# A change to a kernel

A Trainium2 kernel in raw Bass for eight cores. Each change is traced through the code before it is run; then its result is given, and at the end why.

## The inputs

From the reference program:

~~~python
kernel_name = 'mk_macaron_d1_jaxref_1024_be56a3'
def setup_inputs(seed: int = 0):
    np.random.seed(seed)
    _w = jnp.asarray
    def _L0_attn_setup():
        import jax, jax.numpy as jnp
        import numpy as np
        EMBED_DIM = 1024
        key = jax.random.key(seed)
        ks = jax.random.split(key, 9)
        s = 1.0 / np.sqrt(EMBED_DIM)
        d = EMBED_DIM
        return {'x': jax.random.normal(ks[0], (4, 2048, d), dtype=jnp.float32), 'Wq': jax.random.normal(ks[1], (d, d), dtype=jnp.float32) * s, 'bq': jnp.zeros((d,), dtype=jnp.float32), 'Wk': jax.random.normal(ks[2], (d, d), dtype=jnp.float32) * s, 'bk': jnp.zeros((d,), dtype=jnp.float32), 'Wv': jax.random.normal(ks[3], (d, d), dtype=jnp.float32) * s, 'bv': jnp.zeros((d,), dtype=jnp.float32), 'Wo': jax.random.normal(ks[4], (d, d), dtype=jnp.float32) * s, 'bo': jnp.zeros((d,), dtype=jnp.float32)}
    _L0_attn_in = _L0_attn_setup()
    def _L0_ffn_setup():
        import jax, jax.numpy as jnp
        import numpy as np
        B, S, D_MODEL, D_HIDDEN = (4, 2048, 1024, 4096)
        def act_quant(x):
            scale = 127.0 / jnp.clip(jnp.max(jnp.abs(x), axis=-1, keepdims=True), 1e-05)
            return jnp.clip(jnp.round(x * scale), -128, 127) / scale
        def weight_quant(w):
            scale = 1.0 / jnp.clip(jnp.mean(jnp.abs(w)), 1e-05)
            return jnp.clip(jnp.round(w * scale), -1, 1) / scale
        def bit_linear(x, w):
            xq = x + jax.lax.stop_gradient(act_quant(x) - x)
            wq = w + jax.lax.stop_gradient(weight_quant(w) - w)
            return jnp.einsum('bsd,hd->bsh', xq, wq)
        def depthwise_conv1d(x_bcl, w, b):
            y = jax.lax.conv_general_dilated(x_bcl, w, window_strides=(1,), padding=[(1, 1)], dimension_numbers=('NCH', 'OIH', 'NCH'), feature_group_count=x_bcl.shape[1])
            return y + b[None, :, None]
        key = jax.random.key(seed)
        ks = jax.random.split(key, 5)
        lim1 = 1.0 / np.sqrt(D_MODEL)
        lim2 = 1.0 / np.sqrt(D_HIDDEN)
        limc = 1.0 / np.sqrt(3.0)
        return {'x': jax.random.normal(ks[0], (B, S, D_MODEL), dtype=jnp.float32), 'w1': jax.random.uniform(ks[1], (D_HIDDEN, D_MODEL), jnp.float32, -lim1, lim1), 'conv_w': jax.random.uniform(ks[2], (D_HIDDEN, 1, 3), jnp.float32, -limc, limc), 'conv_b': jax.random.uniform(ks[3], (D_HIDDEN,), jnp.float32, -limc, limc), 'w2': jax.random.uniform(ks[4], (D_MODEL, D_HIDDEN), jnp.float32, -lim2, lim2)}
    _L0_ffn_in = _L0_ffn_setup()
    _d = {
        "L0_attn_x": _L0_attn_in["x"],
        "L0_attn_Wq": _L0_attn_in["Wq"],
        "L0_attn_bq": _L0_attn_in["bq"],
        "L0_attn_Wk": _L0_attn_in["Wk"],
        "L0_attn_bk": _L0_attn_in["bk"],
        "L0_attn_Wv": _L0_attn_in["Wv"],
        "L0_attn_bv": _L0_attn_in["bv"],
        "L0_attn_Wo": _L0_attn_in["Wo"],
        "L0_attn_bo": _L0_attn_in["bo"],
        "L0_ffn_w1": _L0_ffn_in["w1"],
        "L0_ffn_conv_w": _L0_ffn_in["conv_w"],
        "L0_ffn_conv_b": _L0_ffn_in["conv_b"],
        "L0_ffn_w2": _L0_ffn_in["w2"],
    }
    _x0 = _d["L0_attn_x"]
    _d["L0_attn_x"] = jax.random.normal(jax.random.fold_in(jax.random.key(seed), 1), (16, 2048, 1024), dtype=_x0.dtype)
    del _x0
    return _d
~~~

## The kernel

This version passes the check below. Parts that the changes do not touch are left out, as marked.

~~~python
import math
import dataclasses
import numpy as np
import ml_dtypes
import concourse.bass as bass
import concourse.mybir as mybir
from concourse.bass_utils import run_bass_kernel_spmd
F32 = mybir.dt.float32
BF16 = mybir.dt.bfloat16
ALU = mybir.AluOpType
ACT = mybir.ActivationFunctionType
AX = mybir.AxisListType
M1 = 12582912.0
M2 = 6755399441055744.0
S, D, H, NSEQ, TG = 2048, 1024, 4096, 2, 512
NT = S * NSEQ
NDC, NHC, NKC, NKG = D // 128, H // 128, S // 128, S // 512
NG, GPS, TPG = NT // TG, S // TG, TG // 128
NE = 2 * (GPS - 1) * NSEQ
NM, NK2, NY, LAG = 3, 20, 36, 14
# ... lines 21 to 24 left out
        self.sem = nc.alloc_semaphore(name)
# ... lines 26 to 29 left out
    def after(self, *key):
        self.n += 1
        self.now[key] = self.n
        return self.sem, 1
    def after_dma(self, *key):
        self.n += 16
        self.now[key] = self.n
        return self.sem, 16
    def also(self, *key):
        self.now[key] = self.n
    def at(self, *key):
        return self.sem, 1 if self.known is None else self.known[key]
    def so_far(self):
        return self.sem, self.n
# ... lines 44 to 47 left out
    def wait_ge(self, sem, value):
        if value > self.seen.get(id(sem), 0):
            self.e.wait_ge(sem, value)
            self.seen[id(sem)] = value
# ... lines 52 to 57 left out
        self.top = 0
        self.uid = 0
    def take(self, name, cols, dtype):
        n = cols * (4 if dtype == F32 else 2)
        n = (n + 63) // 64 * 64
        assert self.top + n <= self.size, (name, self.top, n, self.size)
        self.uid += 1
        t = self.nc.alloc_sbuf_tensor_at(f'c{self.uid}_{name}', [128, cols], dtype,
                                         offset=self.addr + self.top)
        self.top += n
        return t.ap()
# ... lines 69 to 106 left out
def before_in_tmp(pair):
    return max((m for m in range(max(0, pair - 6), pair) if not on_vector(m) and m % 2 == pair % 2), default=None)
# ... lines 109 to 114 stand in the diff
ON_ACT = (3, 7, 11, 15)
SUM_W2 = {2: 7, 5: 0, 7: 1, 9: 2, 11: 3, 13: 4, 15: 5, 16: 6}
def build(known):
# ... lines 118 to 121 left out
    d_x = dram('x_in', [NT, D], F32, 'ExternalInput')
# ... lines 123 to 130 left out
    d_out = dram('out', [NT, D], F32, 'ExternalOutput')
    d_x1 = dram('x1d', [NT, D], F32)
    d_x2 = dram('x2d', [NT, D], F32)
# ... lines 134 to 137 left out
    pma = [nc.alloc_psum_tensor(f'pma{i}', [128, 1024], F32).ap() for i in range(2)]
    po = nc.alloc_psum_tensor('po', [128, 1024], F32).ap()
    pmx = nc.alloc_psum_tensor('pmx', [128, 512], F32).ap()
    pst = nc.alloc_psum_tensor('pst', [128, 512], F32).ap()
# ... lines 142 to 144 left out
    ptk = pst.bitcast(BF16)
    sb = Sbuf(nc)
    ident = sb.take('ident', 128, BF16)
    onesr = sb.take('onesr', 128, F32)
    onesc = sb.take('onesc', 1, F32)
    magic = sb.take('magic', 1, F32)
# ... lines 151 to 159 left out
        sb.top = floor
# ... lines 161 to 172 left out
    f_sq = sb.take('F_sq', D, F32)
    f_k1tm = f_sq.bitcast(BF16)[:, 0:D]
    f_xe = sb.take('F_xe', D, F32)
    f_abs = [f_xe[:, i * TG:(i + 1) * TG] for i in range(2)]
    k1e_at = sb.top
    f_k1e = sb.take('F_k1e', NDC * NE, BF16)
    f_g1e = sb.take('F_g1e', NE, F32)
    f_ln = sb.take('F_ln', 48, F32)
# ... lines 181 to 193 left out
        return place[:, n % 2 * 2048:(n % 2 + 1) * 2048]
    sb.top = ffn_end
# ... lines 196 to 207 stand in the diff
    a_m = [over(16 * i, 'a_m' + 'hl'[i], NDC * D, BF16) for i in range(2)]
    a_vo = [over(32 + 16 * i, 'a_vo' + 'hl'[i], NDC * D, BF16) for i in range(2)]
    p_acc = [over(4 * i, f'p_acc{i}', D, F32) for i in range(2)]
    r_P = [over(4 * i, 'r_P' + 'hl'[i], S, BF16) for i in range(2)]
    r_PT = [over(8 + 4 * i, 'r_PT' + 'hl'[i], S, BF16) for i in range(2)]
    r_x = [over(16 + 4 * i, f'r_x{i}', D, F32) for i in range(2)]
# ... lines 214 to 228 left out
    def signal(name):
        return Sig(nc, name, known)
    ld_const, ld_m2 = signal('ld_const'), signal('ld_m2')
    ld_w1 = [signal(f'ld_w1_{n}') for n in range(16)]
    ld_w2 = [signal(f'ld_w2_{n}') for n in range(8)]
    st_m1 = [signal(f'st_m1_{i}') for i in range(NM)]
    st_m2 = signal('st_m2')
    ld_m1 = [signal(f'ld_m1_{i}') for i in range(NM)]
    ld_x = [signal(f'ld_x{i}') for i in range(2)]
    ld_r, ld_e = signal('ld_r'), signal('ld_e')
    ld_b, ld_mv = signal('ld_b'), signal('ld_mv')
# ... lines 240 to 245 stand in the diff
    st_mv = signal('st_mv')
    st_q = [signal('st_q0'), signal('st_q1')]
    sum_done, wtr_done = signal('sum_done'), signal('wtr_done')
    mm1_done, mm2_done = signal('mm1_done'), signal('mm2_done')
    prod_done, at_tr = signal('prod_done'), signal('at_tr')
    v_done, q_done = signal('v_done'), signal('q_done')
# ... lines 252 to 280 stand in the diff
                if i < 6:
                    q.wait_ge(*act_done.at(run, 'sq', n, i - 2))
                else:
# ... lines 284 to 289 stand in the diff
            if c >= NM:
                q.wait_ge(*mm1_done.at(run, 2 * (c - NM) + 1))
# ... lines 292 to 309 stand in the diff
            if run == 0 and G == 0:
                weight_transfers(q, m1_pair)
            if p + 1 < NG:
# ... lines 313 to 320 left out
                if t == 15:
# ... lines 322 to 327 stand in the diff
            if G >= 0 and G % 2 and G // 2 + NM < NG * NHC // 2:
                m1_pair(G // 2 + NM)
# ... lines 330 to 333 left out
            if quad(G) and quad(G)[2] == 1:
                g, a, _ = quad(G)
                n = 4 * g + a
                if n:
                    q.wait_ge(*pool_done.at(run, 'out', n - 1))
                q.e.dma_start(out=f_xr, in_=src[n * 128:(n + 1) * 128, :]).then_inc(*ld_r.after_dma(run, n))
            if quad(G - 2) and quad(G - 2)[2] == 7:
                g, a, _ = quad(G - 2)
# ... lines 342 to 347 stand in the diff
        q.wait_ge(*st_out.at(run, n))
    def weight_transfers(q, m1_pair):
        def w2_piece(t):
            place = q_place[W2_PLACE[t]]
            q.e.dma_start(out=place, in_=d_w['w2'][t * 128:(t + 1) * 128, :]).then_inc(*ld_w2[t].after_dma('w2'))
# ... lines 353 to 393 left out
    def key_loads(q, s):
# ... lines 395 to 404 left out
        for hl in range(2):
            q.e.dma_start(out=a_vo[hl], in_=d_vo[hl]).then_inc(*ld_vo.after_dma(s))
        for i in range(2, 4):
            key_load(q, s, i)
        q.wait_ge(*pv_done.at(s - 1, NKC - 1))
        q.wait_ge(*st_x[(NKC - 1) % 2].at('a', s - 1, NKC - 1))
        q.wait_ge(*st_x[(NKC - 2) % 2].at('a', s - 1, NKC - 2))
        for hl in range(2):
# ... lines 413 to 419 stand in the diff
                q.wait_ge(*v_done.at(s, NKC - 1))
                q.wait_ge(*st_mv.at('m'))
            if i % 4 == 0:
                for n in (2, 3):
                    q.wait_ge(*st_q[n % 2].at(s, i + n))
            if i >= 2:
# ... lines 426 to 458 stand in the diff
                weight_matmuls(q)
            if 0 <= p < NG:
                g, j = p, t
                if j == 0:
                    q.wait_ge(*act_done.at(run, 'k1', g, 3))
                    q.wait_ge(*pool_done.at(run, 'edges', g))
# ... lines 465 to 467 left out
                for h in range(2):
                    for dc in range(NDC):
                        ins = q.e.matmul(pma[G % 2][:, 255 + 257 * h:512 + 257 * h],
# ... lines 471 to 474 left out
            if 1 <= p <= NG:
                if t == 2:
# ... lines 477 to 480 left out
                    for a in range(TPG):
                        ins = q.e.transpose(pst[:, a * 128:(a + 1) * 128], mx[:, a * 128:(a + 1) * 128], identf)
                    ins.then_inc(*ffn_tr.after(run, 'mx', p - 1))
                if t == 3:
                    q.wait_ge(*vec_done.at(run, 's2', p - 1))
# ... lines 486 to 494 stand in the diff
                        q.wait_ge(*act_done.at(run, 'g1e'))
                    q.wait_ge(*vec_done.at(run, 'g1', n))
                    for a in range(TPG):
                        ins = spread(pst[:, a * 128:(a + 1) * 128], f_ln[:, 36 + a:37 + a], 128)
                    ins.then_inc(*ffn_tr.after(run, 'g1', n))
                if t in (14, 16, 18, 20):
# ... lines 501 to 503 left out
                    for dc in range(NDC):
                        ins = q.e.transpose(ptk[:, dc * 128:(dc + 1) * 128], f_k1tm[:, dc * 128:(dc + 1) * 128], ident)
                    ins.then_inc(*ffn_tr.after(run, 'k1', n, i))
            if quad(G):
# ... lines 508 to 513 left out
                for j in range(4 * k, 4 * k + 4):
                    pair = g * NHC + a // 2 * 16 + j // 2
                    q.wait_ge(*(vec_done if on_vector(pair) else act_done).at(run, 'k2', pair))
                    for e in range(2):
                        lo = k2_at(g, j, a // 2) + a % 2 * 128
                        ins = q.e.matmul(po[:, e * 512:(e + 1) * 512].rearrange('p (c n) -> p c n', c=4),
                                         f_k2[:, lo:lo + 128], blocks(f_m2T, 4 * e * H + j * 128, H, 4, 128),
                                         start=j == 0, stop=j == NHC - 1)
                ins.then_inc(*mm2_done.after(run, G))
            if run == 0 and G in P_HIGH[0:NDC]:
# ... lines 524 to 529 stand in the diff
            q.e.matmul(po[:, 0:1], onesc.to_broadcast([128, 128]), q_acc, start=True, stop=True
                       ).then_inc(*sum_done.after(w))
            for n in range(16):
# ... lines 533 to 537 left out
                for c in range(16):
                    ins = q.e.transpose(q_ptr[n % 2][:, c * 128:(c + 1) * 128], q_mq[n % 2][:, c * 128:(c + 1) * 128],
# ... lines 540 to 599 left out
        for dc in range(NDC):
# ... lines 601 to 616 left out
    def key_matmuls(q, s):
# ... lines 618 to 631 left out
        def queries(n):
# ... lines 633 to 637 left out
            for dc in range(NDC):
                ins = three(q, psc[2 + n % 2], cols(a_m, dc * D + c * 128, 128),
# ... lines 640 to 643 left out
        for i in range(NKC):
# ... lines 645 to 647 left out
            if i >= 4:
                for n in range(2 * i - 8, 2 * i - 6):
# ... lines 650 to 656 stand in the diff
            elif g == 0:
                q.wait_ge(*vec_done.at('l V', s, NKC - 2))
            elif g >= 2:
                q.wait_ge(*vec_done.at('l Q', s, 4 * NDC - 4 + g))
            for dc in range(NDC):
                ins = three(q, psc[g], cols(r_q[i % 2], dc * 128, 128), cols(a_K, dc * S + g * 512, 512),
                            dc == 0, dc == NDC - 1)
            ins.then_inc(*sc_done.after(s, i, g))
# ... lines 665 to 670 stand in the diff
            else:
                q.wait_ge(*(vec_done if n % 2 else act_done).at('l T', s, NKC - 1, n))
            for c in range(8):
                lo = half * 1024 + c * 128
                ins = q.e.transpose(ptr[n % 2][:, c * 128:(c + 1) * 128], r_P[hl][:, lo:lo + 128], ident)
            ins.then_inc(*at_tr.after('r', s, n))
        def values(i):
            q.wait_ge(*act_done.at('r T', s, 4 * i + 2))
# ... lines 679 to 684 stand in the diff
            ins.then_inc(*pv_done.after(s, i))
        for i in range(NKC + 1):
            if i < NKC:
                q.wait_ge(*ld_q[i % 2].at(s, i))
            for g in range(NKG):
                if i < NKC:
                    scores(i, g)
                if i:
                    if g == 0:
                        transposes(i - 1, 0)
# ... lines 695 to 700 stand in the diff
                values(i - 1)
    def vector_program(q):
        v = q.e
        def own():
            q.wait_ge(*vec_done.so_far())
        q.wait_ge(*ld_const.at('all'))
# ... lines 707 to 712 left out
        v.tensor_scalar(kap, kap, M2, M2, ALU.add, ALU.subtract).then_inc(*vec_done.after())
        own()
# ... lines 715 to 727 stand in the diff
                       ).then_inc(*vec_done.after(w, 'red', n))
    def weight_vectors(q):
        v = q.e
        def scale(w, last):
            q.wait_ge(*act_done.at(w, 'red', last))
            q.wait_ge(*vec_done.so_far())
# ... lines 734 to 780 left out
    def ffn_vectors(q, run):
        v = q.e
        def ln(n):
# ... lines 784 to 795 stand in the diff
            v.tensor_tensor(col(24), col(16), col(20), ALU.mult).then_inc(*vec_done.after())
            q.wait_ge(*vec_done.so_far())
# ... lines 798 to 815 stand in the diff
            n = p + 1
            if run == 0 and p < 0 and t % 2 == 0 and t // 2 < 16 - len(ON_ACT):
                weight_sum(q, 'w1', next(summed))
# ... lines 819 to 850 left out
            if n < NG:
                if t in (1, 3, 7, 9):
                    i = (1, 3, 7, 9).index(t)
                    q.wait_ge(*act_done.at(run, 'sum', n, i))
                    v.tensor_scalar(f_ln[:, i:i + 1], f_ln[:, i:i + 1], -1.0 / D, None, ALU.mult
                                    ).then_inc(*vec_done.after(run, 'mean', n, i))
                if t in (2, 4, 8, 10):
                    i = (2, 4, 8, 10).index(t)
                    q.wait_ge(*act_done.at(run, 'sq', n, i))
                    v.reduce_max(f_ln[:, 8 + i:9 + i], f_sq, AX.X).then_inc(*vec_done.after(run, 'sqmax', n, i))
                if t == 10:
# ... lines 862 to 871 stand in the diff
            if 0 <= p < NG:
                y = y_tile(p, t)
                q.wait_ge(*act_done.at(run, 'tap', G))
                v.scalar_tensor_tensor(y, two(pma[G % 2][:, 256:768]), convc[1][:, t:t + 1], y, ALU.mult, ALU.add
# ... lines 876 to 879 left out
            if quantised(G) and on_vector(pair_of(G)):
# ... lines 881 to 883 left out
                v.tensor_tensor(y, y, s2, ALU.mult).then_inc(*vec_done.after(run, 'scaled', pair))
                q.wait_ge(*mm2_done.at(run, k2_free(pair)))
# ... lines 886 to 891 stand in the diff
                split_low(q, P_HIGH.index(G - 1))
            if run == 0 and G - 3 in P_HIGH[0:NDC]:
                m = P_HIGH.index(G - 3)
                n = 2 * m + 1
                q.wait_ge(*at_tr.at(n))
# ... lines 897 to 950 left out
        dc, h = divmod(n % (2 * NDC), 2)
# ... lines 952 to 969 left out
        v.scalar_tensor_tensor(x, x, 1.0, a_ub, ALU.mult, ALU.mult, accum_out=st[:, 6:7]
                               ).then_inc(*vec_done.after())
# ... lines 972 to 976 left out
    def key_vectors(q, s):
# ... lines 978 to 984 left out
        for i in range(NKC):
# ... lines 986 to 990 left out
            v.tensor_tensor(a_V[1][:, i * D:(i + 1) * D], v_bank(i), a_V[0][:, i * D:(i + 1) * D], ALU.subtract
                            ).then_inc(*vec_done.after('l V', s, i))
            if i >= 4:
                for n in range(2 * i - 8, 2 * i - 6):
# ... lines 995 to 1001 stand in the diff
            for g in range(NKG):
                q.wait_ge(*sc_done.at(s, i, g))
                v.reduce_max(st[:, g:g + 1], psc[g], AX.X).then_inc(*vec_done.after())
            q.wait_ge(*vec_done.so_far())
            v.reduce_max(st[:, 4:5], st[:, 0:4], AX.X).then_inc(*vec_done.after())
            q.wait_ge(*vec_done.so_far())
# ... lines 1008 to 1040 left out
        for i in range(NKC + 1):
# ... lines 1042 to 1046 left out
                split(i)
            if s + 1 < NSEQ and i >= NKC - 1:
# ... lines 1049 to 1054 stand in the diff
        a = q.e
        for n in range(16):
# ... lines 1057 to 1085 stand in the diff
            if run == 0 and p < 0 and t in (4, 11, 17, 23):
                weight_abs(q, 'w1', ON_ACT[(4, 11, 17, 23).index(t)])
# ... lines 1088 to 1104 left out
            if quantised(G - 1):
                g, h, m = quantised(G - 1)
                pair = g * NHC + h * 16 + m
                if not on_vector(pair):
# ... lines 1109 to 1111 left out
                    a.activation(f_k2[:, pair % NK2 * 512:(pair % NK2 + 1) * 512], f_tmp[pair % 2], ACT.Identity,
                                 bias=nmagic).then_inc(*act_done.after(run, 'k2', pair))
            if n < NG:
                if t in (0, 2, 6, 8):
# ... lines 1116 to 1122 stand in the diff
                    i = (1, 3, 7, 9).index(t)
                    q.wait_ge(*vec_done.at(run, 'mean', n, i))
                    a.activation(f_sq, f_x[i % 2], ACT.Square, bias=f_ln[:, i:i + 1], accum_out=f_ln[:, 4 + i:5 + i]
                                 ).then_inc(*act_done.after(run, 'sq', n, i))
# ... lines 1127 to 1132 stand in the diff
                        q.wait_ge(*vec_done.at(run, 'hs', NHC * (n - 1) - 1))
                    a.activation(f_g1bc[n % 2][:, 1:1 + TG], pst, ACT.Copy).then_inc(*act_done.after(run, 'g1bc', n))
                if t in (14, 16, 18, 20):
                    i = (t - 14) // 2
                    q.wait_ge(*ffn_tr.at(run, 'k1', n, i))
# ... lines 1138 to 1145 left out
            if quad(G) and quad(G)[2] == 7:
                g, i, _ = quad(G)
                m = 4 * g + i
                q.wait_ge(*mm2_done.at(run, G))
                if m:
                    q.wait_ge(*st_out.at(run, m - 1))
                else:
                    q.wait_ge(*pool_done.at(run, 'k1e'))
                for h in range(2):
                    a.activation(f_out[:, h * 512:(h + 1) * 512], po[:, h * 512:(h + 1) * 512], ACT.Copy,
                                 scale=f_f[g % 2][:, i:i + 1]).then_inc(*act_done.after(run, 'out', m))
# ... lines 1157 to 1162 stand in the diff
                m = P_HIGH.index(G - 3)
                n = 2 * m
                q.wait_ge(*at_tr.at(n))
                a.activation(blocks(p_w['o'][0], m * 128, D, NDC, 128), eight(ptr[0]), ACT.Copy
                             ).then_inc(*act_done.after('p T', n))
# ... lines 1168 to 1172 left out
        q.e.activation(q_junk, half_piece(w, n), ACT.Abs, accum_out=q_red[w][:, n:n + 1]
                       ).then_inc(*act_done.after(w, 'red', n))
# ... lines 1175 to 1191 left out
        hi, _ = split_to(m)
# ... lines 1193 to 1228 left out
        dc, h = divmod(n % (2 * NDC), 2)
        hi, _ = cols(a_m if n >= 2 * NDC else a_vo, dc * D + h * 512, 512)
# ... lines 1231 to 1238 left out
        a.activation(l_junk, x, ACT.Copy, accum_out=st[:, 0:1]).then_inc(*act_done.after('l sum', s, i))
        q.wait_ge(*vec_done.at('l mean', s, i))
        a.activation(l_junk, x, ACT.Square, bias=st[:, 1:2], accum_out=st[:, 2:3]
                     ).then_inc(*act_done.after('l sq', s, i))
# ... lines 1243 to 1252 left out
    def key_scalars(q, s):
# ... lines 1254 to 1271 left out
        for i in range(NKC):
# ... lines 1273 to 1277 left out
            a.activation(a_V[0][:, i * D:(i + 1) * D], v_bank(i), ACT.Copy).then_inc(*act_done.after('l V', s, i))
            if i >= 4:
                for n in range(2 * i - 8, 2 * i - 6):
# ... lines 1281 to 1287 stand in the diff
            q.wait_ge(*at_tr.at('r', s, n))
            if i:
                q.wait_ge(*pv_done.at(s, i - 1))
            lo = b % 2 * 1024
            a.activation(r_PT[b // 2][:, lo:lo + 1024], ptr[n % 2], ACT.Copy).then_inc(*act_done.after('r T', s, n))
        for i in range(NKC + 1):
            if i:
                transposed(i - 1, 0)
                transposed(i - 1, 2)
            if i < NKC:
                st = r_st[i % 2]
                q.wait_ge(*vec_done.at('bias', s, i))
                if i >= 2:
                    q.wait_ge(*vec_done.at('r lo', s, i - 2))
                else:
                    q.wait_ge(*st_mv.at('m'))
                for g in range(NKG):
                    a.activation(r_e[i % 2][:, g * 512:(g + 1) * 512], psc[g], ACT.Exp, bias=st[:, 6:7], scale=SC,
                                 accum_out=st[:, 8 + g:9 + g]).then_inc(*act_done.after('exp', s, i, g))
            if s + 1 < NSEQ and i >= NKC - 1:
# ... lines 1308 to 1336 stand in the diff
            if quantised(G) and not on_vector(pair_of(G)):
# ... lines 1338 to 1343 left out
                v.tensor_tensor(two(tmp), y, s2, ALU.mult).then_inc(*pool_done.after(run, 'scaled', pair))
# ... lines 1345 to 1350 stand in the diff
                    q.wait_ge(*ld_x[i % 2].at(run, n, 4 + i))
                    q.wait_ge(*vec_done.at(run, 'c9', n))
                    x = f_x[i % 2]
                    v.tensor_scalar(x, x, f_ln[:, i:i + 1], f_ln[:, 32 + i:33 + i], ALU.add, ALU.mult
                                    ).then_inc(*pool_done.after(run, 'xk', n, i))
                if t == 22:
# ... lines 1357 to 1361 left out
                    for side, c in ((0, 0), (1, W1 - 1)):
                        k, b = edge(n, side), f_k1[n % 2]
                        to, g1 = blocks(b, c, W1, NDC, 1), f_g1bc[n % 2][:, c:c + 1]
# ... lines 1365 to 1367 left out
                        else:
                            v.tensor_copy(to, blocks(f_k1e, k, NE, NDC, 1)).then_inc(*pool_done.after())
                            v.tensor_copy(g1, f_g1e[:, k:k + 1]).then_inc(*pool_done.after())
                    pool_done.also(run, 'edges', n)
            if quad(G - 1) and quad(G - 1)[2] == 7:
                g, i, _ = quad(G - 1)
                m = 4 * g + i
# ... lines 1375 to 1380 stand in the diff
        block.vector(lambda e: vector_program(Queue(e)))
        block.scalar(lambda e: scalar_program(Queue(e)))
        block.gpsimd(lambda e: pool_program(Queue(e)))
    return nc, {s.name: s.now for s in signals}
def build_core():
    _, known = build({})
# ... lines 1387 to 1426 left out
~~~

## The check

Each version is built for the chip and then run in the instruction-level simulator with its race detector on. The run must end, and the outputs must be finite and agree with the reference within bounds. A version can fail by a data race, a semaphore race, a deadlock, NaN or inf, wrong values, a read of memory that it has not written, or a refusal by the build. The simulator fills memory that was never written with NaN and refuses most reads of bytes that still belong to an earlier tile. The race detector takes semaphore waits and drains, with what follows from them, as order. Queue order serves between TensorE's matmuls and transposes, except in the row-tile case below; on another engine it does not order a compute instruction's write after an earlier compute instruction's read, whatever the distance. It also counts as data races, when nothing orders them, two engines on one PSUM bank and 32-partition quadrant, reads included; two matmuls from different row tiles of one tiling mode into one bank and quadrant; and two Pool instructions in which different Q7 cores both read or both write the same 16 partitions, the cores being counted from each operand's start partition. A wait on an engine's compute instruction covers its earlier compute instructions. Most reads of SBUF or PSUM bytes last written under another tensor's name are refused, padding included.

## Change 1, to the kernel above

~~~diff
--- before.py
+++ after.py
@@ -109,6 +109,9 @@
 DRAIN = NHC * NG
 P_LOAD = [DRAIN + 1] * 2 + [DRAIN + 7 + 4 * m for m in range(6)] + [DRAIN + 36, DRAIN + 37] + [DRAIN + 38] * 2 + [None] * 20
 P_HIGH = [DRAIN + 5 + 4 * m for m in range(8)] + [DRAIN + 38 + m for m in range(4)]
+SP_STEPS = {5: 3, 7: 2, 9: 3, 11: 2, 15: 1}
+ROW_STEPS = {4: 3, 6: 2, 8: 3, 10: 2, 12: 1, 14: 1, 16: 9}
+PE_STEPS = {4: 1, 6: 2, 8: 2, 10: 2, 12: 2}
 KEY_AT = 24
 W1_PLACE = (4, 5, 1, 6, 2, 7, 3, 0)
 W2_PLACE = (4, 5, 1, 6, 2, 7, 3, 8)
@@ -196,12 +199,14 @@
     a_c = sb.take('a_c', NDC, F32)
     a_s0 = sb.take('a_s0', 1, F32)
     a_r = sb.take('a_r', NKC, F32)
+    r_st = [sb.take(f'r_st{i}', 16, F32) for i in range(2)]
+    f_le = sb.take('F_le', 48, F32)
+    sb.top -= 192
     p_b = {w: sb.take(f'p_b{w}', NDC, F32) for w in 'qkv'}
     p_bs = [sb.take(f'p_bs{hl}', NDC, BF16) for hl in 'hl']
     p_bb = sb.take('p_bb', NDC + 1, F32)
     sb.top = k1e_at
     l_st = [sb.take(f'l_st{i}', 8, F32) for i in range(2)]
-    r_st = [sb.take(f'r_st{i}', 16, F32) for i in range(2)]
     def over(kb, name, n, dtype):
         sb.top = floor + kb * 1024
         return sb.take(name, n, dtype)
@@ -240,6 +245,7 @@
     ld_p = [signal(f'ld_p{i}') for i in range(4)]
     ld_q = [signal('ld_q0'), signal('ld_q1')]
     ld_l = [signal('ld_l0'), signal('ld_l1')]
+    ld_rx = [signal('ld_rx0'), signal('ld_rx1')]
     ld_vo = signal('ld_vo')
     st_x = [signal(f'st_x{i}') for i in range(2)]
     st_out = signal('st_out')
@@ -252,29 +258,25 @@
     sc_done, pv_done = signal('sc_done'), signal('pv_done')
     ffn_tr = signal('ffn_tr')
     vec_done, act_done, pool_done = signal('vec_done'), signal('act_done'), signal('pool_done')
-    bar = signal('bar')
-    signals = [ld_const, *ld_w1, *ld_w2, *st_m1, st_m2, ld_m2, *ld_m1, *ld_x, ld_r, ld_e, ld_b, ld_mv, *ld_p, *ld_q, *ld_l, ld_vo, *st_x, st_out, st_mv, *st_q,
+    signals = [ld_const, *ld_w1, *ld_w2, *st_m1, st_m2, ld_m2, *ld_m1, *ld_x, ld_r, ld_e, ld_b, ld_mv, *ld_p, *ld_q, *ld_l, *ld_rx, ld_vo, *st_x, st_out, st_mv, *st_q,
                sum_done, wtr_done, mm1_done, mm2_done, prod_done, at_tr, v_done, q_done, sc_done, pv_done, ffn_tr,
-               vec_done, act_done, pool_done, bar]
-    loads = [ld_const, *ld_w2, *st_m1, st_m2, ld_m2, *ld_m1, *ld_x, ld_r, ld_e, ld_b, ld_mv, *ld_p, *ld_q, *ld_l, ld_vo, st_out]
-    stores = [*ld_w1, *st_x, st_mv, *st_q]
-    def barrier(q, who, k):
-        for s in loads if who == 'y' else stores if who == 's' else ():
-            if s.n:
-                q.wait_ge(*s.so_far())
-        q.e.drain().then_inc(*bar.after(who, k))
-        q.e.wait_ge(bar.sem, 5 * k)
+               vec_done, act_done, pool_done]
+    def steps(head, n):
+        for _ in range(n):
+            next(head)
     def sync_program(q):
         q.e.dma_start(out=ident, in_=d_ident).then_inc(*ld_const.after_dma('ident'))
         for i in range(3):
             q.e.dma_start(out=convc[i], in_=d_cw[i]).then_inc(*ld_const.after_dma('cw', i))
         q.e.dma_start(out=convb, in_=d_cb).then_inc(*ld_const.after_dma('all'))
-        ffn_loads(q, 0, d_x, d_x1)
+        for _ in ffn_loads(q, 0, d_x, d_x1):
+            pass
+        head = ffn_loads(q, 1, d_x2, d_out)
         for s in range(NSEQ):
             key_loads(q, s)
-            row_loads(q, s)
-        barrier(q, 'y', 1)
-        ffn_loads(q, 1, d_x2, d_out)
+            row_loads(q, s, head)
+        for _ in head:
+            pass
     def ffn_loads(q, run, src, dst):
         def x_tile(n, i):
             if i >= 2:
@@ -284,6 +286,8 @@
                     q.wait_ge(*vec_done.at(run, 'k1', n, i - 6))
             elif n:
                 q.wait_ge(*vec_done.at(run, 'k1', n - 1, i + 2))
+            elif run:
+                q.wait_ge(*vec_done.at('l r', NSEQ - 1, NKC - 2 + i))
             r = n * TG + i % 4 * 128
             q.e.dma_start(out=f_x[i % 2], in_=src[r:r + 128, :]).then_inc(*ld_x[i % 2].after_dma(run, n, i))
         def m1_pair(c):
@@ -292,18 +296,18 @@
             j = 2 * c % NHC
             q.e.dma_start(out=f_m1T[c % NM], in_=d_mT['w1'][:, j * D:(j + 2) * D]
                           ).then_inc(*ld_m1[c % NM].after_dma(run, c))
-        for s in range(NSEQ):
-            for b in range(1, GPS):
-                e, r = 2 * (s * (GPS - 1) + b - 1), s * S + b * TG - 1
-                q.e.dma_start(out=f_xe[e:e + 2, :], in_=src[r:r + 2, :]).then_inc(*ld_e.after_dma(run))
         x_tile(0, 0)
         x_tile(0, 1)
-        if run:
-            for c in range(NM):
-                m1_pair(c)
         for G in range(-NHC, LAST):
             p, t = divmod(G, NHC)
-            if run and G == -NHC + 20:
+            if run and G == -NHC + 12:
+                q.wait_ge(*sc_done.at(NSEQ - 1, NKC - 1, NKG - 1))
+                for c in range(NM):
+                    m1_pair(c)
+            if run and G == 0:
+                q.wait_ge(*pv_done.at(NSEQ - 1, NKC - 1))
+                for i in range(2):
+                    q.wait_ge(*st_x[i].at('a', NSEQ - 1, NKC - 2 + i))
                 for i in range(4):
                     q.e.dma_start(out=f_m2T[:, i * 8 * D:(i + 1) * 8 * D],
                                   in_=d_mT['w2'][:, i * 8 * D:(i + 1) * 8 * D]).then_inc(*ld_m2.after_dma(run))
@@ -322,6 +326,14 @@
                     x_tile(p + 1, 6)
                 if t == 17:
                     x_tile(p + 1, 7)
+            if G == -NHC + 10:
+                if run:
+                    q.wait_ge(*st_x[0].at('a', NSEQ - 1, 12))
+                    q.wait_ge(*st_q[0].at(NSEQ - 1, 14))
+                for s in range(NSEQ):
+                    for b in range(1, GPS):
+                        e, r = 2 * (s * (GPS - 1) + b - 1), s * S + b * TG - 1
+                        q.e.dma_start(out=f_xe[e:e + 2, :], in_=src[r:r + 2, :]).then_inc(*ld_e.after_dma(run))
             if t == 24 and p + 2 < NG:
                 x_tile(p + 2, 0)
                 x_tile(p + 2, 1)
@@ -342,6 +354,8 @@
                 n = 4 * g + a
                 q.wait_ge(*pool_done.at(run, 'out', n))
                 q.e.dma_start(out=dst[n * 128:(n + 1) * 128, :], in_=f_out).then_inc(*st_out.after_dma(run, n))
+            if G < 0:
+                yield
         n = 4 * NG - 1
         q.wait_ge(*pool_done.at(run, 'out', n))
         q.e.dma_start(out=dst[n * 128:(n + 1) * 128, :], in_=f_out).then_inc(*st_out.after_dma(run, n))
@@ -413,7 +427,7 @@
             q.e.dma_start(out=a_m[hl], in_=d_m[hl]).then_inc(*ld_mv.after_dma(s))
         for i in range(4, NKC):
             key_load(q, s, i)
-    def row_loads(q, s):
+    def row_loads(q, s, head):
         for i in range(NKC):
             t = s * NKC + i
             if i == 0:
@@ -426,33 +440,30 @@
                 q.wait_ge(*sc_done.at(s, i - 2, NKG - 1))
             for hl in range(2):
                 q.e.dma_start(out=r_q[i % 2][hl], in_=d_q[hl][t]).then_inc(*ld_q[i % 2].after_dma(s, i))
+            if s == NSEQ - 1 and i in SP_STEPS:
+                steps(head, SP_STEPS[i])
             if i >= 2:
                 q.wait_ge(*st_x[i % 2].at('a', s, i - 2))
             elif i == 0:
                 q.wait_ge(*q_done.at(s, 4 * NDC - 1))
-            q.e.dma_start(out=r_x[i % 2], in_=d_x1[t * 128:(t + 1) * 128, :]).then_inc(*ld_x[i % 2].after_dma('r', s, i))
+            q.e.dma_start(out=r_x[i % 2], in_=d_x1[t * 128:(t + 1) * 128, :]).then_inc(*ld_rx[i % 2].after_dma('r', s, i))
             if s == 0 and i == 2:
                 for n in range(2):
                     key_load(q, 1, n)
     def tensor_program(q):
         q.wait_ge(*ld_const.at('all'))
-        ffn_matmuls(q, 0)
+        for _ in ffn_matmuls(q, 0):
+            pass
+        head = ffn_matmuls(q, 1)
         product_matmuls(q)
         for s in range(NSEQ):
             key_matmuls(q, s)
-            row_matmuls(q, s)
-        barrier(q, 't', 1)
-        ffn_matmuls(q, 1)
+            row_matmuls(q, s, head)
+        for _ in head:
+            pass
     def ffn_matmuls(q, run):
         def spread(dst, col, n):
             return q.e.matmul(dst, col.to_broadcast([n, 128]), identf[0:n, 0:n], start=True, stop=True)
-        q.wait_ge(*pool_done.at(run, 'k1e'))
-        for dc in range(NDC):
-            ins = q.e.transpose(ptk[:, dc * NE:(dc + 1) * NE], f_k1tm[0:NE, dc * 128:(dc + 1) * 128],
-                                ident[0:NE, 0:NE])
-        ins.then_inc(*ffn_tr.after(run, 'k1e'))
-        q.wait_ge(*act_done.at(run, 'k1e'))
-        spread(pst[:, 0:NE], f_ln[0:NE, 47:48], NE).then_inc(*ffn_tr.after(run, 'g1e'))
         for G in range(-NHC, LAST):
             p, t = divmod(G, NHC)
             if run == 0 and G == 0:
@@ -486,9 +497,21 @@
                     for a in range(TPG):
                         ins = spread(pst[:, a * 128:(a + 1) * 128], f_s2[:, 12 + a:13 + a], 128)
                     ins.then_inc(*ffn_tr.after(run, 's2', p - 1))
+            if G == -NHC + 11:
+                if run:
+                    q.wait_ge(*vec_done.at('r T', NSEQ - 1, 4 * NKC - 5))
+                q.wait_ge(*pool_done.at(run, 'k1e'))
+                for dc in range(NDC):
+                    ins = q.e.transpose(ptk[:, dc * NE:(dc + 1) * NE], f_k1tm[0:NE, dc * 128:(dc + 1) * 128],
+                                        ident[0:NE, 0:NE])
+                ins.then_inc(*ffn_tr.after(run, 'k1e'))
+                q.wait_ge(*act_done.at(run, 'k1e'))
+                spread(pst[:, 0:NE], f_le[0:NE, 47:48], NE).then_inc(*ffn_tr.after(run, 'g1e'))
             n = p + 1
             if n < NG:
                 if t == 12:
+                    if run and n == 0:
+                        q.wait_ge(*vec_done.at('r T', NSEQ - 1, 4 * NKC - 1))
                     if n >= 2:
                         q.wait_ge(*act_done.at(run, 's2bc', n - 2))
                     else:
@@ -524,6 +547,8 @@
                 product_transposes(q, P_HIGH.index(G))
             if run == 0 and G == DRAIN + 41:
                 output_bias(q)
+            if G < 0:
+                yield
     def weight_matmuls(q):
         for w in ('w1', 'w2'):
             q.wait_ge(*vec_done.at(w, 'sum'))
@@ -650,7 +675,7 @@
                     queries(n)
         for n in range(2 * NKC - 8, 2 * NKC):
             queries(n)
-    def row_matmuls(q, s):
+    def row_matmuls(q, s, head):
         def scores(i, g):
             if i:
                 q.wait_ge(*act_done.at('exp', s, i - 1, g))
@@ -665,6 +690,8 @@
         def transposes(i, b):
             hl, half = divmod(b, 2)
             n = 4 * i + b
+            if (s, i, b) == (NSEQ - 1, NKC - 1, 1):
+                q.wait_ge(*act_done.at(1, 'g1e'))
             q.wait_ge(*vec_done.at('r lo' if hl else 'r hi', s, i))
             if n >= 2:
                 q.wait_ge(*(vec_done if n % 2 else act_done).at('r T', s, n - 2))
@@ -679,6 +706,8 @@
             q.wait_ge(*vec_done.at('r T', s, 4 * i + 3))
             q.wait_ge(*(vec_done.at('x2', s, i - 1) if i else vec_done.at('l V', s, NKC - 1)))
             for kc in range(NKC):
+                if (s, i) == (NSEQ - 1, NKC - 1) and kc in PE_STEPS:
+                    steps(head, PE_STEPS[kc])
                 for h in range(2):
                     ins = three(q, po[:, h * 512:(h + 1) * 512], cols(r_PT, kc * 128, 128),
                                 cols(a_V, kc * D + h * 512, 512), kc == 0, kc == NKC - 1)
@@ -695,6 +724,8 @@
                         transposes(i - 1, 1)
                     elif g < 3:
                         transposes(i - 1, g + 1)
+            if (s, i) == (NSEQ - 1, NKC - 1):
+                steps(head, 12)
             if i == NKC and s + 1 < NSEQ:
                 key_transposes(q, s + 1, 0)
             if i:
@@ -715,13 +746,15 @@
         v.tensor_scalar(magic, kap, (M2 - M1) / 2.0, M1, ALU.mult, ALU.add).then_inc(*vec_done.after())
         own()
         v.tensor_scalar(nmagic, magic, -1.0, None, ALU.mult).then_inc(*vec_done.after())
-        ffn_vectors(q, 0)
+        for _ in ffn_vectors(q, 0):
+            pass
+        head = ffn_vectors(q, 1)
         product_vectors(q)
         for s in range(NSEQ):
             key_vectors(q, s)
-            row_vectors(q, s)
-        barrier(q, 'v', 1)
-        ffn_vectors(q, 1)
+            row_vectors(q, s, head)
+        for _ in head:
+            pass
     def weight_sum(q, w, n):
         q.wait_ge(*(ld_w1[n].at('w1') if w == 'w1' else ld_w2[n // 2].at('w2')))
         q.e.reduce_sum(q_red[w][:, n:n + 1], half_piece(w, n), AX.X, apply_absolute_value=True
@@ -784,12 +817,12 @@
             return f_ln[:, n:n + 4]
         def ln_scales(rows, c, *key):
             def col(n):
-                return f_ln[0:rows, n:n + c]
+                return (f_le if key[0] == 'e' else f_ln)[0:rows, n:n + c]
             q.wait_ge(*vec_done.so_far())
             v.tensor_scalar(col(4), col(4), 1.0 / D, 1e-5, ALU.mult, ALU.add).then_inc(*vec_done.after(run, 'var', *key))
         def ln_rest(rows, c, *key):
             def col(n):
-                return f_ln[0:rows, n:n + c]
+                return (f_le if key[0] == 'e' else f_ln)[0:rows, n:n + c]
             q.wait_ge(*act_done.at(run, 'sd', *key))
             v.reciprocal(col(20), col(12)).then_inc(*vec_done.after())
             q.wait_ge(*vec_done.so_far())
@@ -798,18 +831,11 @@
             v.tensor_scalar(col(24), col(24), 1e-5, None, ALU.max).then_inc(*vec_done.after())
             q.wait_ge(*vec_done.so_far())
             v.reciprocal(col(28), col(24)).then_inc(*vec_done.after())
-            g1 = f_ln[0:rows, 47:48] if key[0] == 'e' else col(36)
+            g1 = f_le[0:rows, 47:48] if key[0] == 'e' else col(36)
             v.tensor_scalar(g1, col(24), 1.0 / 127.0, None, ALU.mult).then_inc(*vec_done.after(run, 'g1', *key))
             q.wait_ge(*vec_done.so_far())
             v.scalar_tensor_tensor(col(32), col(28), 127.0, col(20), ALU.mult, ALU.mult
                                    ).then_inc(*vec_done.after(run, 'c9', *key))
-        e = slice(0, NE)
-        q.wait_ge(*act_done.at(run, 'sum', 'e'))
-        v.tensor_scalar(f_ln[e, 0:1], f_ln[e, 0:1], -1.0 / D, None, ALU.mult).then_inc(*vec_done.after(run, 'mean', 'e'))
-        q.wait_ge(*act_done.at(run, 'sq', 'e'))
-        v.reduce_max(f_ln[e, 8:9], f_sq[e, :], AX.X).then_inc(*vec_done.after())
-        ln_scales(NE, 1, 'e')
-        ln_rest(NE, 1, 'e')
         summed = iter([n for n in range(16) if n not in ON_ACT])
         for G in range(-NHC, LAST):
             p, t = divmod(G, NHC)
@@ -862,10 +888,21 @@
                     ln_scales(128, 4, n)
                 if t == 11:
                     ln_rest(128, 4, n)
+                if G == -NHC + 11:
+                    e = slice(0, NE)
+                    q.wait_ge(*act_done.at(run, 'sum', 'e'))
+                    v.tensor_scalar(f_le[e, 0:1], f_le[e, 0:1], -1.0 / D, None, ALU.mult
+                                    ).then_inc(*vec_done.after(run, 'mean', 'e'))
+                    q.wait_ge(*act_done.at(run, 'sq', 'e'))
+                    v.reduce_max(f_le[e, 8:9], f_sq[e, :], AX.X).then_inc(*vec_done.after())
+                    ln_scales(NE, 1, 'e')
+                    ln_rest(NE, 1, 'e')
                 if t in (13, 15, 17, 19):
                     i = (t - 13) // 2
                     if i:
                         q.wait_ge(*ffn_tr.at(run, 'k1', n, i - 1))
+                    elif n == 0:
+                        q.wait_ge(*ffn_tr.at(run, 'k1e'))
                     q.wait_ge(*pool_done.at(run, 'xk', n, i))
                     v.tensor_scalar(f_k1tm, f_x[i % 2], magic, magic, ALU.add, ALU.subtract
                                     ).then_inc(*vec_done.after(run, 'k1', n, i))
@@ -886,6 +923,8 @@
                 q.wait_ge(*vec_done.at(run, 'scaled', pair))
                 v.tensor_scalar(two(f_k2[:, pair % NK2 * 512:(pair % NK2 + 1) * 512]), y, magic, magic, ALU.add,
                                 ALU.subtract).then_inc(*vec_done.after(run, 'k2', pair))
+            if G < 0:
+                yield
             if run == 0 and G == DRAIN + 4:
                 bias_vectors(q)
             if run == 0 and G - 1 in P_HIGH:
@@ -995,7 +1034,7 @@
                     query(n)
         for n in range(2 * NKC - 8, 2 * NKC):
             query(n)
-    def row_vectors(q, s):
+    def row_vectors(q, s, head):
         v = q.e
         def softmax(i):
             st = r_st[i % 2]
@@ -1049,6 +1088,8 @@
                 if i == NKC:
                     key_copy(q, s + 1, 0)
                 key_norm(q, s + 1, i - NKC + 1)
+            if s == NSEQ - 1 and i in ROW_STEPS:
+                steps(head, ROW_STEPS[i])
             if i:
                 out(i - 1)
     def scalar_program(q):
@@ -1057,29 +1098,34 @@
             a.dma_start(out=half_piece('w1', n).rearrange('p (t d) -> p t d', t=2),
                         in_=d_w['w1'][n * 256:(n + 1) * 256, :].rearrange('(t p) d -> p t d', p=128)
                         ).then_inc(*ld_w1[n].after_dma('w1'))
-        ffn_scalars(q, 0)
+        for _ in ffn_scalars(q, 0):
+            pass
+        head = ffn_scalars(q, 1)
         product_scalars(q)
         for s in range(NSEQ):
             key_scalars(q, s)
-            row_scalars(q, s)
-        barrier(q, 's', 1)
-        ffn_scalars(q, 1)
+            row_scalars(q, s, head)
+        for _ in head:
+            pass
     def ffn_scalars(q, run):
         a = q.e
-        e = slice(0, NE)
-        q.wait_ge(*ld_e.at(run))
-        a.activation(f_sq[e, :], f_xe[e, :], ACT.Copy, accum_out=f_ln[e, 0:1]).then_inc(*act_done.after(run, 'sum', 'e'))
-        q.wait_ge(*vec_done.at(run, 'mean', 'e'))
-        a.activation(f_sq[e, :], f_xe[e, :], ACT.Square, bias=f_ln[e, 0:1], accum_out=f_ln[e, 4:5]
-                     ).then_inc(*act_done.after(run, 'sq', 'e'))
-        q.wait_ge(*vec_done.at(run, 'var', 'e'))
-        a.activation(f_ln[e, 12:20].rearrange('p (c n) -> p c n', c=2)[:, :, 0:1],
-                     f_ln[e, 4:12].rearrange('p (c n) -> p c n', c=2)[:, :, 0:1], ACT.Sqrt
-                     ).then_inc(*act_done.after(run, 'sd', 'e'))
-        q.wait_ge(*ffn_tr.at(run, 'k1e'))
-        a.activation(f_k1e, ptk[:, 0:NDC * NE], ACT.Copy).then_inc(*act_done.after(run, 'k1e'))
-        q.wait_ge(*ffn_tr.at(run, 'g1e'))
-        a.activation(f_g1e, pst[:, 0:NE], ACT.Copy).then_inc(*act_done.after(run, 'g1e'))
+        def edges():
+            e = slice(0, NE)
+            q.wait_ge(*ld_e.at(run))
+            q.wait_ge(*vec_done.at(run, 'sqmax', 0, 3))
+            a.activation(f_sq[e, :], f_xe[e, :], ACT.Copy, accum_out=f_le[e, 0:1]).then_inc(*act_done.after(run, 'sum', 'e'))
+            q.wait_ge(*vec_done.at(run, 'mean', 'e'))
+            a.activation(f_sq[e, :], f_xe[e, :], ACT.Square, bias=f_le[e, 0:1], accum_out=f_le[e, 4:5]
+                         ).then_inc(*act_done.after(run, 'sq', 'e'))
+            q.wait_ge(*vec_done.at(run, 'var', 'e'))
+            a.activation(f_le[e, 12:20].rearrange('p (c n) -> p c n', c=2)[:, :, 0:1],
+                         f_le[e, 4:12].rearrange('p (c n) -> p c n', c=2)[:, :, 0:1], ACT.Sqrt
+                         ).then_inc(*act_done.after(run, 'sd', 'e'))
+        def edge_copies():
+            q.wait_ge(*ffn_tr.at(run, 'k1e'))
+            a.activation(f_k1e, ptk[:, 0:NDC * NE], ACT.Copy).then_inc(*act_done.after(run, 'k1e'))
+            q.wait_ge(*ffn_tr.at(run, 'g1e'))
+            a.activation(f_g1e, pst[:, 0:NE], ACT.Copy).then_inc(*act_done.after(run, 'g1e'))
         for G in range(-NHC, LAST):
             p, t = divmod(G, NHC)
             n = p + 1
@@ -1116,7 +1162,8 @@
                     i = (0, 2, 6, 8).index(t)
                     q.wait_ge(*ld_x[i % 2].at(run, n, i))
                     q.wait_ge(*vec_done.at(run, 'sqmax', n, i - 1) if i else
-                              ffn_tr.at(run, 'k1', n - 1, 3) if n else pool_done.at(run, 'k1e'))
+                              ffn_tr.at(run, 'k1', n - 1, 3) if n else at_tr.at('l', NSEQ - 1, NKC - 1, 1) if run else
+                              ld_x[0].at(run, n, 0))
                     a.activation(f_sq, f_x[i % 2], ACT.Copy, accum_out=f_ln[:, i:i + 1]
                                  ).then_inc(*act_done.after(run, 'sum', n, i))
                 if t in (1, 3, 7, 9):
@@ -1127,6 +1174,10 @@
                 if t == 10:
                     q.wait_ge(*vec_done.at(run, 'var', n))
                     a.activation(f_ln[:, 12:20], f_ln[:, 4:12], ACT.Sqrt).then_inc(*act_done.after(run, 'sd', n))
+                if G == -NHC + 11:
+                    edges()
+                    yield
+                    edge_copies()
                 if t == 12:
                     q.wait_ge(*ffn_tr.at(run, 'g1', n))
                     if n >= 2:
@@ -1157,6 +1208,8 @@
             if 0 <= p < NG:
                 q.wait_ge(*vec_done.at(run, 'y', G))
                 a.activation(y_tile(p, t), y_tile(p, t), ACT.Silu).then_inc(*act_done.after(run, 'silu', G))
+            if G < 0:
+                yield
             if run == 0 and G in P_HIGH:
                 split_high(q, P_HIGH.index(G))
             if run == 0 and G - 3 in P_HIGH[0:NDC]:
@@ -1281,7 +1334,7 @@
                     query(n)
         for n in range(2 * NKC - 8, 2 * NKC):
             query(n)
-    def row_scalars(q, s):
+    def row_scalars(q, s, head):
         a = q.e
         def transposed(i, b):
             n = 4 * i + b
@@ -1308,29 +1361,30 @@
                 if i == NKC:
                     key_copy_scalars(q, s + 1, 0)
                 key_norm_scalars(q, s + 1, i - NKC + 1)
+            if s == NSEQ - 1 and i in ROW_STEPS:
+                steps(head, ROW_STEPS[i])
+            if s == NSEQ - 1 and i == NKC - 1:
+                steps(head, 1)
             if i:
                 t = s * NKC + i - 1
                 q.wait_ge(*vec_done.at('x2', s, i - 1))
                 a.dma_start(out=d_x2[t * 128:(t + 1) * 128, :], in_=r_x[(i - 1) % 2]
                             ).then_inc(*st_x[(i - 1) % 2].after_dma('a', s, i - 1))
     def pool_program(q):
-        ffn_pool(q, 0)
+        for _ in ffn_pool(q, 0):
+            pass
+        head = ffn_pool(q, 1)
         q.wait_ge(*act_done.at('p ob'))
         for s in range(NSEQ):
             for i in range(NKC):
-                q.wait_ge(*ld_x[i % 2].at('r', s, i))
+                q.wait_ge(*ld_rx[i % 2].at('r', s, i))
                 q.e.tensor_tensor(r_x[i % 2], r_x[i % 2], a_ob, ALU.add).then_inc(*pool_done.after('xb', s, i))
-        barrier(q, 'p', 1)
-        ffn_pool(q, 1)
+                if (s, i) == (NSEQ - 1, NKC - 2):
+                    steps(head, 12)
+        for _ in head:
+            pass
     def ffn_pool(q, run):
         v = q.e
-        e = slice(0, NE)
-        q.wait_ge(*vec_done.at(run, 'c9', 'e'))
-        v.tensor_scalar(f_xe[e, :], f_xe[e, :], f_ln[e, 0:1], f_ln[e, 32:33], ALU.add, ALU.mult
-                        ).then_inc(*pool_done.after())
-        q.wait_ge(*pool_done.so_far())
-        v.tensor_scalar(f_k1tm[e, :], f_xe[e, :], magic[e, :], magic[e, :], ALU.add, ALU.subtract
-                        ).then_inc(*pool_done.after(run, 'k1e'))
         for G in range(-NHC, LAST):
             p, t = divmod(G, NHC)
             n = p + 1
@@ -1345,6 +1399,14 @@
                 q.wait_ge(*pool_done.at(run, 'scaled', pair))
                 v.tensor_scalar(tmp, tmp, magic, onesc, ALU.add, ALU.mult
                                 ).then_inc(*pool_done.after(run, 'k2', pair))
+            if G == -NHC + 11:
+                e = slice(0, NE)
+                q.wait_ge(*vec_done.at(run, 'c9', 'e'))
+                v.tensor_scalar(f_xe[e, :], f_xe[e, :], f_le[e, 0:1], f_le[e, 32:33], ALU.add, ALU.mult
+                                ).then_inc(*pool_done.after())
+                q.wait_ge(*pool_done.so_far())
+                v.tensor_scalar(f_k1tm[e, :], f_xe[e, :], magic[e, :], magic[e, :], ALU.add, ALU.subtract
+                                ).then_inc(*pool_done.after(run, 'k1e'))
             if n < NG:
                 if t in (12, 14, 16, 18):
                     i = (t - 12) // 2
@@ -1375,6 +1437,8 @@
                 q.wait_ge(*act_done.at(run, 'out', m))
                 q.wait_ge(*ld_r.at(run, m))
                 v.tensor_tensor(f_out, f_out, f_xr, ALU.add).then_inc(*pool_done.after(run, 'out', m))
+            if G < 0:
+                yield
     with nc.Block() as block:
         block.sync(lambda e: sync_program(Queue(e)))
         block.tensor(lambda e: tensor_program(Queue(e)))
~~~

### Trace

1. The hunks in order.
- Constants: `SP_STEPS`, `ROW_STEPS`, `PE_STEPS`.
- SBUF: `r_st` moves from `k1e_at` to after `a_r`; new `f_le` (192 B) shares bytes with `p_b`.
- Signals: `ld_rx` added, `bar` and `barrier` removed.
- SP: `ffn_loads` becomes a generator; run 1 gains waits for `f_x`, `f_m1T`, `f_m2T`; edge loads into `f_xe` move to t=10.
- PE: edge transposes in `ptk`/`pst` move to t=11; `transposes(15,1)` waits `g1e`; steps go into `row_matmuls`.
- Vector, Scalar, Pool: edge layernorm moves to t=11 on `f_le`; generators are stepped in the last row phase; Pool waits `ld_rx`.

2. Step counts. The generators yield once per G<0; Scalar yields once more between `edges()` and `edge_copies()`.
- Vector: i=4 t=0..2; i=6 t=3,4; i=8 t=5..7; i=10 t=8,9; i=12 t=10; i=14 t=11; i=16 t=12..20.
- Scalar: the same to t=10; i=14 does `edges()`, i=15 `edge_copies()`, i=16 t=12..20.
- PE: 12 steps (t=0..11) at i=15 before `values(14)`, then 1+2+2+2+2=9 (t=12..20) inside `values(15)`.
- SP: 11 steps, t=0..10. Pool: 12 steps after `xb` 14.
No generator runs out, so `next` raises nothing.

3. First trips: can a cycle form? Scalar i=4, t=0 waits `ld_x[0].at(1,0,0)`. SP issues it at i=5, after `sc_done.at(s, i - 2, NKG - 1)` for row 3 and the `r_x` load of row 4, which needs store 2, issued by Scalar at i=3. Scalar t=1 waits `mean` from Vector t=1, and Vector t=2 waits `sq`. Both engines have emitted exp and split of row 4 by then, so neither waits on later row work. The lines that place x tiles 2 to 5 are left out; a tile waiting for `sq` (0,1) fits SP t=3,4 at i=7, since Scalar emits it at i=6. Closed on the printed lines.

4. Middle trip, the edges. Scalar i=14 waits `ld_e`, issued by SP at i=15 after `st_x[0].at('a', 1, 12)` and `sc_done` of row 13. Scalar issued store 12 at i=13, and `scores(13)` needs only exp 12. SP's wait therefore needs nothing behind `edges()`. Vector i=14 answers `mean`, `var`, `c9`; Scalar answers `sum`, `sq`, `sd`, all without PE. Pool, after `xb` 14, waits `c9` and gives `k1e`. Only then does Scalar emit store 13, needing `out(13)` on Vector after its steps and `values(13)` on PE, which does not wait for the head. No cycle.

5. PE at i=15. It waits `'r T'` 59, which is Vector's copy of (14,3) at its i=15, before the split of row 15. Then it waits `act_done.at(run, 'k1e')`, from Scalar i=15 after exp 15. Exp 15 needs `scores(15,g)`, which PE issued before the steps. `values(14)` follows, and Scalar waits `x2` 14 only after its step. Closed.

6. Last trip. `values(15)` first waits `r T` 62 and 63, emitted by Scalar and Vector before their nine steps. At kc=4 PE does t=12 (`g1` spread); at kc=6 t=14 needs `k1` (0,0). Vector t=13 needs `xk` (0,0) from Pool, which has only `xb` 15 in front; its `ld_rx` needs `st_x[1]` 13, issued by Scalar at i=14. Scalar t=12 waits `ffn_tr` `g1` from kc=4. Vector t=15, 17, 19 wait the transposes of PE t=14, 16, 18, all inside `values(15)`. SP has left the row loop and waits at t=12 only for the last scores, so tiles 6 and 7 load after `k1` 0 and 1. `out(15)` comes after Vector's steps, but no step waits for it. No deadlock.

7. PSUM. Does `ptk` collide with attention's transposes? The definition of `ptr` is left out. The `r T` waits fit odd n in `pst`'s bank: PE writes `ptk` after 59, and `(NSEQ - 1, NKC - 1, 1)` waits `act_done.at(1, 'g1e')` before n=61 overwrites it. At t=12 it waits 63. On that assignment every read is finished before the next write. The open accumulation in `values(15)` is in `po`; the spread's start flag clears only its own bank and quadrants, as the Trainium skill's PSUM page says, so the sum survives.

8. `f_le`. `sb.top -= 192` puts three 64-byte `p_b` on it. Run 0 finishes `f_le` at t=11, while the visible `p_b`-related work starts at DRAIN+4; the load's line is left out. In run 1 the columns read are 0, 4, 8, 12, 16, 20, 24, 28, 32 and 47. Each is written first: 0 and 4 by `accum_out`, 8 by `reduce_max`, 12 and 16 by the Sqrt of columns 4 and 8, the rest by Vector. No column last written as `p_b` is read. `r_st` must leave `k1e_at`: the old place overlaps `f_k1e` and `f_g1e`, which Scalar now writes at i=15 while `out(14)` is still to read row 14's statistics. The new place is separate, and growth is 128 bytes.

9. `f_sq` and `f_xe`. `edges()` waits `sqmax` (0,3), so Vector's last read of `f_sq` precedes the overwrite. Pool's `f_k1tm` write follows `c9` `e`, after Vector's `reduce_max`. Vector's first `f_k1tm` waits `ffn_tr` `k1e`, which implies Pool's write and PE's read. Pool's second edge instruction has `pool_done.so_far()` before it. All edge operands start at partition 0 and lie in SBUF for Pool.

10. DRAM. Run 1's x tiles 0..3 are sequence 0, whose stores SP awaited in `row_loads(0)` and `key_loads(1)`. The last edge pair is rows 3583 and 3584, tiles 11 and 12 of sequence 1: 12 is waited for here, 11 at i=13 through `st_x[1]`. A later store cannot fill wait 12, because row 14's load was held behind it. Tiles 14 and 15 are awaited at G=0.

11. Removed barrier: buffer reuse. `f_x` waits `l r` 14 and 15, `f_sq` waits `at_tr` `l`, `f_m1T` the last scores, `f_m2T` `pv_done` 15 plus stores 14 and 15. `f_g1bc` and `f_k1` are written at t=12..20 while `values(15)` still reads `r_PT` and `a_V`. The offsets of `f_k1`, `f_g1bc` and `a_V` are left out, so this cannot be closed; no printed line shows an overlap. `pma` is written at G=0 after `act_done` `k1` (0,3), behind exp 15. `ld_rx` splits `ld_x`, and Pool is the only printed waiter.

12. Nothing printed fails. The riskiest new access is the `ptk` write between row transposes; the waits on `r T` 59 and on `g1e` close it. The remaining doubt is the hidden placement of `f_k1` against `a_V`, and of x tiles 2 to 5 in SP's steps. The forecast is a pass.

Verdict before the run: it passes the check (chance of passing: 77 in 100).

### Result

The version passed the check. It also gave the right result on a Trainium2 chip.

## Why change 1 passed

A near version deadlocked:

~~~text
DeadlockException: Deadlock detected!
simulate(): machine quiescent with 5 timeline(s) still parked — deadlock:
  Core 0: ACT waits for PE, PE waits for ACT.
  Core 0: ACT is stuck at I-39447 (EventSemaphore, just before kernel.py:1125): ffn_tr (Sem166) is 58 and must be >= 59. PE I-21077 (Matmult, kernel.py:505) would add 1, but comes 75 instructions after I-21002, where PE is stuck; 57 more instructions would add to it.
[cut]
~~~

From that version to this one:

~~~diff
--- before.py
+++ after.py
@@ -1122,4 +1122,5 @@
                          f_le[e, 4:12].rearrange('p (c n) -> p c n', c=2)[:, :, 0:1], ACT.Sqrt
                          ).then_inc(*act_done.after(run, 'sd', 'e'))
+        def edge_copies():
             q.wait_ge(*ffn_tr.at(run, 'k1e'))
             a.activation(f_k1e, ptk[:, 0:NDC * NE], ACT.Copy).then_inc(*act_done.after(run, 'k1e'))
@@ -1176,4 +1177,6 @@
                 if G == -NHC + 11:
                     edges()
+                    yield
+                    edge_copies()
                 if t == 12:
                     q.wait_ge(*ffn_tr.at(run, 'g1', n))
@@ -1361,4 +1364,6 @@
             if s == NSEQ - 1 and i in ROW_STEPS:
                 steps(head, ROW_STEPS[i])
+            if s == NSEQ - 1 and i == NKC - 1:
+                steps(head, 1)
             if i:
                 t = s * NKC + i - 1
~~~

The place that could most easily have broken is the handshake between Scalar and PE over the edge copies. PE reaches the edge transposes only in `steps(head, 12)` at i=15. Before them on its queue stand `scores(15, g)` and the transposes of row 14. Of those, `transposes(14, 2)` has n=58 and waits for Scalar's copy `'r T'` 56 (`n - 2`, even, so on `act_done`). Scalar emits that copy at the top of its own i=15, in `transposed(i - 1, 0)`.

The near version kept the copies inside `edges()`, so Scalar waited for `ffn_tr` `k1e` at i=14 and never reached that line. The message fits: `ffn_tr` is 58, which is run 0's total (2 for the edges, 5 × 8 for `g1` and `k1`, 2 × 8 for `mx` and `s2`), and 59 is run 1's `k1e`. PE is stuck 75 instructions ahead of it, likely at `transposes(14, 2)`.

The `yield` before `edge_copies()`, with `steps(head, 1)` at i=15, puts the copies after `transposed(14, 0)`, `transposed(14, 2)` and exp 15, yet before the wait for `x2` 14. The deciding rule comes from the code: a wait on an in-order queue must not precede work that its producer needs.

The trace in hindsight. The forecast was right. Step 5 decided it: PE's edge wait is served by Scalar at i=15 after exp 15. It did not say why i=14 is too early, namely that PE's row 14 transposes stand in front and need `transposed(14, 0)`.

Step 4 is false in "`scores(13)` needs only exp 12": on PE's queue `transposes(12, 2)` also precedes the last of these scores and waits for Scalar's `'r T'` 48. Scalar emits that at the top of i=13, so the conclusion held. Its "Only then" is also too strong: Scalar's store 13 comes after `edges()`, whose last wait is Vector's `var`, and does not wait for Pool's `k1e`.

Steps 3, 7 and 11 rested partly on left-out lines: x tiles 2 to 5, `ptr`, and the places of `f_k1` and `a_V`. The pass settles these doubts for the simulator; the chip run gave the right result.

To carry over. When one engine's later-phase work is interleaved into an earlier loop, check for each new cross-engine wait what stands before its producer on the producer's queue, and whether the waiting engine has already emitted what that work needs.
